# A change to a kernel

A Trainium2 kernel in Tile for eight cores. Each change is traced through the code before it is run; then its result is given, and at the end why.

## The inputs

From the reference program:

~~~python
kernel_name = 'mk_seq_postln_d1_jaxref_r4_fb3145'
~~~

The reference program's inputs, by name, type and shape, before any split over the cores:

~~~text
L0_attn_hidden_states: bfloat16 [8, 2048, 256]
L0_attn_in_proj_w: bfloat16 [1024, 256]
L0_attn_conv1d_w: bfloat16 [512, 4]
L0_attn_conv1d_b: bfloat16 [512]
L0_attn_x_proj_w: bfloat16 [48, 512]
L0_attn_dt_proj_w: bfloat16 [512, 16]
L0_attn_dt_proj_b: bfloat16 [512]
L0_attn_A_log: bfloat16 [512, 16]
L0_attn_D_param: bfloat16 [512]
L0_attn_out_proj_w: bfloat16 [256, 512]
L0_ffn_gate_w: bfloat16 [8, 256]
L0_ffn_ln_w: bfloat16 [256]
L0_ffn_ln_b: bfloat16 [256]
L0_ffn_fc1s: bfloat16 [8, 1024, 256]
L0_ffn_b1s: bfloat16 [8, 1024]
L0_ffn_fc2s: bfloat16 [8, 256, 1024]
L0_ffn_b2s: bfloat16 [8, 256]
~~~

## The kernel

This version passes the check below. Parts that the changes do not touch are left out, as marked.

~~~python
from concourse import mybir
import concourse.bass as bass
from concourse.libnrt import PhysicalAddress, get_dma_mask_from_physical, logical_to_physical_core_id
from concourse.masks import make_identity
from concourse.kernels.custom_comms.mesh import tile_mesh_allgather_device, tile_mesh_alltoall_device
F32 = mybir.dt.float32
BF = mybir.dt.bfloat16
I32 = mybir.dt.int32
AF = mybir.ActivationFunctionType
OP = mybir.AluOpType
AX = mybir.AxisListType
ET = mybir.EngineType
PSUM = bass.MemoryType.PSUM
DRAM = bass.MemoryType.DRAM
L, DM, DI, NS = 2048, 256, 512, 16
T = 1024
NCH = T // 128
NE, FF, CAP = 8, 1024, 32
KTOP = 2048.0
EPS = 1e-5
NTH = 7
BASE, SIZE = (0, 12), (12, 4)
GROUPS = [list(range(8))]
def input_shard_spec():
    return {"L0_attn_hidden_states": (("core_a", "core_b", "hbm"), None, None)}
def kernel(tc, ins, outs):
    nc = tc.nc
    I = {k[3:]: v for k, v in ins.items()}
    hid = I["attn_hidden_states"][0]
    with tc.tile_pool(name="const", bufs=1) as cp, tc.tile_pool(name="dram", bufs=1, space=DRAM) as dp:
        ident = cp.tile([128, 128], BF, name="ident")
        make_identity(nc, ident[:])
        xr = cp.tile([128, 16, 264], F32, name="xr")
        yb = cp.tile([128, 16, 256], BF, name="yb")
        st = cp.tile([128, 16, 2], F32, name="st")
        qv = cp.tile([128, 16, 8], F32, name="qv")
        sc = cp.tile([128, 16, 8], F32, name="sc")
        gsb = cp.tile([128, 8], F32, name="gsb")
        ones = cp.tile([128, 128], BF, name="ones")
        nc.vector.memset(ones[:], 1.0)
        mhalf = cp.tile([128, NCH], F32, name="mhalf")
        nc.gpsimd.memset(mhalf[:], -0.5)
        def rsqrt(out, v):
            n = out.shape[1]
            nc.gpsimd.tensor_scalar(out, v, EPS, None, OP.add)
            nc.gpsimd.tensor_tensor(out, out, mhalf[:, 0:n].unsqueeze(2), OP.pow)
        iot = cp.tile([128, CAP, 8], BF, name="iot")
        nc.gpsimd.iota(iot[:], [[1, CAP], [0, 8]], base=0, channel_multiplier=0, allow_small_or_imprecise_dtypes=True)
        tri = cp.tile([128, 128], BF, name="tri")
        nc.gpsimd.affine_select(tri[:], ones[:], pattern=[[1, 128]], compare_op=OP.is_gt, fill=0.0, base=0, channel_multiplier=-1)
        onef = cp.tile([128, 128], F32, name="onef")
        nc.gpsimd.memset(onef[:], 1.0)
        jt, j78, kt, th0, dt8 = (cp.tile([128, NTH], F32, name=k) for k in ("jt", "j78", "kt", "th0", "dt8"))
        for j in range(NTH):
            nc.gpsimd.memset(jt[:, j:j + 1], j + 1.0)
            nc.gpsimd.memset(j78[:, j:j + 1], (j + 1.0) * 7.0 / 8.0)
            nc.gpsimd.memset(kt[:, j:j + 1], 16384.0 - (KTOP if j < 4 else 2 * KTOP))
            nc.gpsimd.memset(th0[:, j:j + 1], 8.0 ** -(j + 1))
            nc.gpsimd.memset(dt8[:, j:j + 1], 8.0 ** -(j + 1) - (8.0 ** -(j + 2) if j < NTH - 1 else 0.0))
        fc1d = dp.tile([8, 128, 2, 1024], BF, name="fc1d")
        fc2d = dp.tile([8, 128, 8, 256], BF, name="fc2d")
        def ln1(h):
            sl = slice(h * NCH, (h + 1) * NCH)
            m, v = st[:, sl, 0:1], st[:, sl, 1:2]
            q, w1, q2, nb, q22, nb2 = (qv[:, sl, i:i + 1] for i in range(6))
            V = nc.vector
            B3 = [128, NCH, 8]
            lt = sc[:, sl, :]
            V.tensor_tensor(lt, gsb[:].unsqueeze(1).broadcast_to(B3), m.broadcast_to(B3), OP.mult)
            V.tensor_tensor(lt, xr[:, sl, 256:264], lt, OP.subtract)
            V.tensor_tensor(lt, lt, q.broadcast_to(B3), OP.mult)
            V.tensor_reduce(w1, lt, AX.X, OP.max)
            V.tensor_tensor(lt, lt, w1.broadcast_to(B3), OP.subtract)
            nc.scalar.activation(lt, lt, AF.Exp)
            V.tensor_reduce(w1, lt, AX.X, OP.add)
            V.reciprocal(w1, w1)
            V.tensor_tensor(lt, lt, w1.broadcast_to(B3), OP.mult)
            yield
            V.tensor_tensor(w1, q, q, OP.mult)
            V.tensor_tensor(w1, w1, v, OP.mult)
            rsqrt(w1, w1)
            yield
            yield
            yield
            V.tensor_tensor(q2, q, w1, OP.mult)
            V.scalar_tensor_tensor(nb, m, -1.0, q2, OP.mult, OP.mult)
            V.tensor_scalar(q22, q, 2.0, None, OP.mult)
            V.scalar_tensor_tensor(nb2, m, -1.0, q22, OP.mult, OP.mult)
            yield
            for c in range(h * NCH, (h + 1) * NCH):
                nc.scalar.activation(yb[:, c, :], xr[:, c, 0:256], AF.Identity, bias=qv[:, c, 3:4], scale=qv[:, c, 2:3])
                nc.scalar.activation(xr[:, c, 0:256], xr[:, c, 0:256], AF.Identity, bias=qv[:, c, 5:6], scale=qv[:, c, 4:5])
                yield
        with tc.tile_pool(name="mw", bufs=1) as mw, \
             tc.tile_pool(name="mm", bufs=2) as mm, \
             tc.tile_pool(name="mps", bufs=2, space=PSUM) as ps, \
             tc.tile_pool(name="yps", bufs=1, space=PSUM) as yps:
            winT = mw.tile([128, 2, 1024], BF, name="winT")
            nc.sync.dma_start_transpose(out=winT[:, :, 0:512], in_=I["attn_in_proj_w"][0:512, :])
            hTs = []
            for h in range(2):
                hT = mm.tile([128, 2, T], BF, name="hT")
                hTs.append(hT)
            nc.sync.dma_start_transpose(out=hTs[0][:], in_=hid[0:T, :])
            nc.sync.dma_start_transpose(out=winT[:, :, 512:1024], in_=I["attn_in_proj_w"][512:1024, :])
            xpT = mw.tile([128, 4, 48], BF, name="xpT")
            nc.sync.dma_start_transpose(out=xpT[:], in_=I["attn_x_proj_w"][:, :])
            wo = mw.tile([128, 4, 272], BF, name="wo")
            nc.sync.dma_start_transpose(out=wo[:, :, 0:256], in_=I["attn_out_proj_w"][:, :])
            nc.sync.dma_start_transpose(out=hTs[1][:], in_=hid[T:2 * T, :])
            cwb = mw.tile([128, 4, 4], BF, name="cwb")
            nc.scalar.dma_start(out=cwb[:], in_=I["attn_conv1d_w"].rearrange("(t p) k -> p t k", p=128))
            vb = mw.tile([128, 3, 4], BF, name="vb")
# ... lines 114 to 116 left out
            dtwn = mw.tile([128, 4, 16], BF, name="dtwn")
            nc.scalar.dma_start(out=dtwn[:], in_=I["attn_dt_proj_w"].rearrange("(t p) k -> p t k", p=128))
            alb = mw.tile([128, 4, 16], BF, name="alb")
            nc.scalar.dma_start(out=alb[:], in_=I["attn_A_log"].rearrange("(t p) k -> p t k", p=128))
            gwn = mw.tile([8, 256], BF, name="gwn")
            nc.scalar.dma_start(out=gwn[:], in_=I["ffn_gate_w"][:, :])
            won = mm.tile([128, 2, 1024], BF, name="wst", bufs=1)[:, :, 0:512]
            nc.scalar.dma_start(out=won, in_=I["attn_out_proj_w"].rearrange("(k p) d -> p k d", p=128))
            cwf = mw.tile([128, 4, 4], F32, name="cwf")
            nc.vector.tensor_copy(cwf[:], cwb[:])
            dgw = mw.tile([128, 4, 4, 128], BF, name="dgw")
            for d in range(4):
                for k in range(4):
                    nc.vector.tensor_scalar(dgw[:, d, k, :], ident[:], cwf[:, d, k:k + 1], None, OP.mult)
            vf = mw.tile([128, 3, 4], F32, name="vf")
            nc.vector.tensor_copy(vf[:], vb[:])
            negA = mw.tile([128, 4, 16], F32, name="negA")
            nc.scalar.activation(negA[:], alb[:], AF.Exp)
            nc.vector.tensor_scalar(negA[:], negA[:], -1.0, None, OP.mult)
            dgD = mw.tile([128, 4, 128], BF, name="dgD")
            dtwT = mw.tile([16, 512], BF, name="dtwT")
            gT = mw.tile([128, 2, 8], BF, name="gT")
            xcar = mw.tile([128, 4, 3], BF, name="xcar")
            hcar = mw.tile([128, 64], F32, name="hcar")
            crow = [dp.tile([16, T], BF, name=f"crow{h}") for h in range(2)]
            warm = ps.tile([128, 512], F32, name="warm", tag="misc")
            for i in range(28):
                nc.tensor.matmul(warm[:, 0:128], ident[:], ident[:], start=True, stop=True)
            def setup_small():
                tp = ps.tile([128, 512], BF, name="tp", tag="misc")
                for d in range(4):
                    nc.tensor.transpose(tp[0:16, d * 128:(d + 1) * 128], dtwn[:, d, :], ident[:])
                nc.vector.tensor_copy(dtwT[:], tp[0:16, 0:512])
            def setup_gate():
                for d in range(4):
                    nc.vector.tensor_scalar(dgD[:, d, :], ident[:], vf[:, 2, d:d + 1], None, OP.mult)
                tp = ps.tile([128, 512], BF, name="tp", tag="misc")
                for k in range(2):
                    nc.tensor.transpose(tp[:, k * 8:(k + 1) * 8], gwn[:, k * 128:(k + 1) * 128], ident[0:8, 0:8])
                nc.vector.tensor_copy(gT[:], tp[:, 0:16].rearrange("p (k e) -> p k e", k=2))
                tg = ps.tile([128, 512], F32, name="tg", tag="misc")
                for d in range(4):
                    for k in range(2):
                        nc.tensor.matmul(tg[:, d * 8:(d + 1) * 8], won[:, k, d * 128:(d + 1) * 128], gT[:, k, :], start=(k == 0), stop=(k == 1))
                for k in range(2):
                    nc.tensor.matmul(tg[:, 32:40], ones[:], gT[:, k, :], start=(k == 0), stop=(k == 1))
                nc.vector.tensor_copy(wo[:, :, 256:264], tg[:, 0:32].rearrange("p (k e) -> p k e", k=4))
                nc.vector.tensor_copy(gsb[:], tg[:, 32:40])
            S = {}
            def proj(h, fill, evac):
                if h == 0:
                    p = ps.tile([128, T], F32, name="bu")
                    for nb in range(2):
                        fill(p[:, nb * 512:(nb + 1) * 512], nb)
                    evac(p[:], slice(0, T))
                else:
                    for nb in range(2):
                        p = ps.tile([128, 512], F32, name="p", tag="misc")
                        fill(p[:], nb)
                        evac(p[:], slice(nb * 512, (nb + 1) * 512))
            def prologue(h):
                hT = hTs[h]
                direct = h == 0
                A = nc.scalar
                xpre = mm.tile([128, 4, T + 4], BF, name="xpre", bufs=1)
                if h == 0:
                    nc.vector.memset(xpre[:, :, 0:3], 0.0)
                else:
                    A.copy(xpre[:, :, 0:3], xcar[:])
                for et in range(4):
                    def fill(p, nb):
                        for k in range(2):
                            nc.tensor.matmul(p, winT[:, k, et * 128:(et + 1) * 128], hT[:, k, nb * 512:(nb + 1) * 512], start=(k == 0), stop=(k == 1))
                    def evac(p, sl):
                        o = xpre[:, et, 3 + sl.start:3 + sl.stop]
                        if h == 0 and et % 2 == 1:
                            nc.vector.tensor_copy(o, p)
                        else:
                            A.copy(o, p)
                    proj(h, fill, evac)
                    yield 7 + et
                if h == 0:
                    nc.vector.tensor_copy(xcar[:], xpre[:, :, T:T + 3])
                us, szs, deltas, xdts, dgB = [], [], [], [], []
                def do_conv(d):
                    u = mm.tile([128, T], BF, name="u", bufs=7)
                    us.append(u)
                    def fill(p, nb):
                        for k in range(4):
                            nc.tensor.matmul(p, dgw[:, d, k, :], xpre[:, d, k + nb * 512:k + nb * 512 + 512], start=(k == 0), stop=(k == 3))
                    def evac(p, sl):
                        A.activation(u[:, sl], p, AF.Silu if direct else AF.Identity, bias=vf[:, 0, d:d + 1])
                    proj(h, fill, evac)
                def do_z(d, silu):
                    sz = mm.tile([128, T], BF, name="sz", bufs=6)
                    szs.append(sz)
                    def fill(p, nb):
                        for k in range(2):
                            nc.tensor.matmul(p, winT[:, k, 512 + d * 128:512 + (d + 1) * 128], hT[:, k, nb * 512:(nb + 1) * 512], start=(k == 0), stop=(k == 1))
                    def evac(p, sl):
                        if silu:
                            A.activation(sz[:, sl], p, AF.Silu)
                        else:
                            A.copy(sz[:, sl], p)
                    proj(h if silu else 1, fill, evac)
                def silus(ts):
                    for t in ts:
                        A.activation(t[:], t[:], AF.Silu)
                if direct:
                    for d in range(4):
                        do_conv(d)
                    do_z(0, True)
                else:
                    for d in range(3):
                        do_conv(d)
                        yield (11, 13, 15)[d]
                    silus(us[0:2])
                    yield 18
                    do_conv(3)
                    yield 20
                    silus(us[2:4])
                    yield 24
                xd = mm.tile([48, T], BF, name="xd", bufs=1)
                def fill(p, nb):
                    for d in range(4):
                        nc.tensor.matmul(p[0:48, :], xpT[:, d, :], us[d][:, nb * 512:(nb + 1) * 512], start=(d == 0), stop=(d == 3))
                def evac(p, sl):
                    if h == 0:
                        for nb in range(2):
                            nc.vector.tensor_copy(xd[:, nb * 512:(nb + 1) * 512], p[0:48, nb * 512:(nb + 1) * 512])
                    else:
                        A.copy(xd[:, sl], p[0:48, :])
                proj(h, fill, evac)
                yield 25
                if h == 0:
                    setup_small()
                nc.sync.dma_start(out=crow[h][:], in_=xd[32:48, :])
                bt = mm.tile([128, NCH, 16, 2], BF, name="bt", bufs=2)
                p = ps.tile([128, 512], F32, name="p", tag="misc")
                for c in range(NCH):
                    for d in range(4):
                        nc.tensor.matmul(p[:, c * 16:(c + 1) * 16], us[d][:, c * 128:(c + 1) * 128], xpT[:, d, 16:32], start=(d == 0), stop=(d == 3))
                A.copy(bt[:], p[:, 0:NCH * 16].rearrange("p (c n) -> p c n", n=16).unsqueeze(3).broadcast_to([128, NCH, 16, 2]))
                yield 26
                def do_dt(d):
                    dl = mm.tile([128, T], F32, name="dl", bufs=6)
                    deltas.append(dl)
                    def fill(p, nb):
                        nc.tensor.matmul(p, dtwT[:, d * 128:(d + 1) * 128], xd[0:16, nb * 512:(nb + 1) * 512], start=True, stop=True)
                    def evac(p, sl):
                        A.activation(dl[:, sl], p, AF.Softplus if direct else AF.Identity, bias=vf[:, 1, d:d + 1])
                    proj(h, fill, evac)
                def do_xdt(d):
                    xdt = mm.tile([128, T], BF, name="xdt")
                    (nc.vector if h == 0 else nc.gpsimd).tensor_tensor(xdt[:], deltas[d][:], us[d][:], OP.mult)
                    xt = mm.tile([128, NCH, 128], BF, name="xt", bufs=6)
                    nc.sync.dma_start_transpose(out=xt[:], in_=xdt[:])
                    xdts.append(xt)
                def do_dgB(n):
                    t = mm.tile([128, NCH, 128], BF, name="dgB", bufs=17)
                    D4 = [128, NCH, 64, 2]
                    nc.vector.tensor_tensor(t[:].rearrange("p c (t i) -> p c t i", i=2), ident[:].rearrange("p (t i) -> p t i", i=2).unsqueeze(1).broadcast_to(D4), bt[:, :, n, :].unsqueeze(2).broadcast_to(D4), OP.mult)
                    dgB.append(t)
                S[h] = (us, szs, deltas, xdts, dgB, do_dgB)
                if direct:
                    do_z(1, True)
                    for d in range(4):
                        do_dt(d)
                        do_xdt(d)
                    yield 1
                    do_z(2, False)
                    yield 2
                    do_z(3, False)
                    yield 4
                    silus(szs[2:4])
                    yield 0
                else:
                    do_dt(0)
                    yield 27
                    do_dt(1)
                    yield 29
                    def plus(d):
                        for t in deltas[d:d + 2]:
                            A.activation(t[:], t[:], AF.Softplus)
                    plus(0)
                    yield 31
                    do_xdt(0)
                    yield 32
                    do_z(0, False)
                    yield 33
                    do_z(1, False)
                    yield 34
                    silus(szs[0:2])
                    yield 37
                    do_xdt(1)
                    do_dt(2)
                    yield 38
                    do_dt(3)
                    yield 40
                    plus(2)
                    yield 43
                    do_z(2, False)
                    yield 44
                    do_z(3, False)
                    yield 45
                    do_xdt(2)
                    yield 46
                    silus(szs[2:4])
                    yield 49
                    do_xdt(3)
            def outproj(h, ozs):
                hT = hTs[h]
                for c in range(NCH):
                    if h == 1 and c % 2 == 1:
                        p = ps.tile([128, T], F32, name="bu")
                    else:
                        p = ps.tile([128, 512], F32, name="p", tag="misc")
                    sl = slice(c * 128, (c + 1) * 128)
                    for k in range(2):
                        nc.tensor.matmul(p[:, k * 128:(k + 1) * 128], hT[:, k, sl], ident[:], start=(k == 0), stop=False)
                    for k in range(2):
                        nc.tensor.matmul(p[:, 256:264], hT[:, k, sl], gT[:, k, :], start=False, stop=False)
                    for d in range(4):
                        nc.tensor.matmul(p[:, 0:264], ozs[d][:, sl], wo[:, d, 0:264], start=False, stop=(d == 3))
                    cg = h * NCH + c
                    nc.scalar.copy(xr[:, cg, :], p[:, 0:264])
                    b6 = mm.tile([128, 6], F32, name="b6")
                    nc.vector.bn_stats(b6[:], p[:, 0:256])
                    nc.vector.bn_aggr(st[:, cg, :], b6[:])
                    if c % 4 == 3:
                        rsqrt(qv[:, cg - 3:cg + 1, 0:1], st[:, cg - 3:cg + 1, 1:2])
                    yield
                yield
                yield
            def stage_weights():
                for e in range(8):
                    s1 = mm.tile([128, 2, 1024], BF, name="wst", bufs=1)
                    nc.sync.dma_start_transpose(out=s1[:], in_=I["ffn_fc1s"][e])
                    yield
                    nc.sync.dma_start(out=fc1d[e], in_=s1[:])
                    yield
                    s2 = mm.tile([128, 8, 256], BF, name="wst", bufs=1)
                    nc.sync.dma_start_transpose(out=s2[:], in_=I["ffn_fc2s"][e])
                    yield
                    nc.sync.dma_start(out=fc2d[e], in_=s2[:])
                    yield
            OZ = [[], []]
            live = {}
            def feed(i):
                h, d, n = i // 64, i // 16 % 4, i % 16
                us, szs, deltas, xdts, dgB, do_dgB = S[h]
                cb = mm.tile([128, T], BF, name="cb", bufs=3)
                nc.sync.dma_start(out=cb[:], in_=crow[h][n:n + 1, :].partition_broadcast(128))
                dA = mm.tile([128, T], F32, name="dA", bufs=4)
                nc.scalar.activation(dA[:], deltas[d][:], AF.Exp, scale=negA[:, d, n:n + 1])
                live[i] = [cb, dA]
            def fill(i):
                h, d, n = i // 64, i // 16 % 4, i % 16
                xdts, dgB = S[h][3], S[h][4]
                bu = ps.tile([128, T], F32, name="bu")
                for c in range(NCH):
                    nc.tensor.matmul(bu[:, c * 128:(c + 1) * 128], xdts[d][:, c, :], dgB[n][:, c, :], start=True, stop=True)
                live[i].append(bu)
            def scan(i):
                h, j = i // 64, i % 64
                cb, dA, bu = live[i]
                hh = mm.tile([128, T], BF, name="hh", bufs=3)
                nc.vector.tensor_tensor_scan(hh[:], dA[:], bu[:], 0.0 if h == 0 else hcar[:, j:j + 1], OP.mult, OP.add)
                if h == 0:
                    nc.gpsimd.tensor_copy(hcar[:, j:j + 1], hh[:, T - 1:T])
                gg = mm.tile([128, T], BF, name="gg", bufs=3)
                nc.gpsimd.tensor_tensor(gg[:], hh[:], cb[:], OP.mult)
                live[i] = gg
            def gather_y(i):
                h, d, n = i // 64, i // 16 % 4, i % 16
                us, szs = S[h][0], S[h][1]
                if n == 0:
                    live["y"] = yps.tile([128, T], F32, name="y")
                y, gg = live["y"], live.pop(i)
                for nb in range(2):
                    nc.tensor.matmul(y[:, nb * 512:(nb + 1) * 512], ident[:], gg[:, nb * 512:(nb + 1) * 512], start=(n == 0), stop=False)
                if n == 15:
                    for nb in range(2):
                        nc.tensor.matmul(y[:, nb * 512:(nb + 1) * 512], dgD[:, d, :], us[d][:, nb * 512:(nb + 1) * 512], start=False, stop=True)
                    oz = mm.tile([128, T], BF, name="oz", bufs=4)
                    nc.vector.tensor_tensor(oz[:], szs[d][:], y[:], OP.mult)
                    OZ[h].append(oz)
            def step(g):
                if g is not None:
                    next(g, None)
            def tail0():
                yield from outproj(0, OZ[0])
                yield from ln1(0)
            with tc.manual_schedule(engines={ET.Activation, ET.PE, ET.DVE, ET.Pool, ET.SP}):
                pro0, pro1, wts, t0 = prologue(0), prologue(1), stage_weights(), tail0()
                while len(S) == 0 or len(S[0][3]) < 4:
                    next(pro0)
                S[0][5](0)
                S[0][5](1)
                feed(0)
                feed(1)
                fill(0)
                setup_gate()
                hold, hold0 = 6, 1
                for i in range(130):
                    if i + 2 < 16:
                        S[0][5](i + 2)
# ... lines 424 to 427 left out
                    if i + 1 < 128:
                        fill(i + 1)
                    if i < 128:
                        scan(i)
                    if i >= 2:
                        gather_y(i - 2)
                    if hold0 <= i:
                        hold0 = next(pro0, 999) or 0
                    if hold <= i:
                        hold = next(pro1, 999) or 0
                    if i >= 70:
                        step(t0)
                    if i % 4 == 3:
# ... lines 441 to 447 left out
        with tc.tile_pool(name="ew", bufs=1) as ew, \
             tc.tile_pool(name="em", bufs=2) as em, \
             tc.tile_pool(name="eps", bufs=1, space=PSUM) as ps:
            fc1 = [ew.tile([128, 2, 1024], BF, name=f"fc1_{e}") for e in range(8)]
            fc2 = [ew.tile([128, 8, 256], BF, name=f"fc2_{e}") for e in range(8)]
            loads = [(t[e], dr[e]) for e in range(8) for t, dr in ((fc1, fc1d), (fc2, fc2d))]
            for t, dr in loads[:2]:
                nc.sync.dma_start(out=t[:], in_=dr)
            l1 = ln1(1)
            next(l1)
            se = ew.tile([128, 8, 16], F32, name="se")
            nc.vector.tensor_copy(se[:], sc[:].rearrange("p c e -> p e c"))
            al = ew.tile([128, 8, 16], F32, name="al")
            tile_mesh_alltoall_device(tc, al[:], se[:], replica_groups=GROUPS)
            og = [ew.tile([128, 8, 1024], BF, name=f"og{i}") for i in range(2)]
            lwb = ew.tile([128, 2, 2], BF, name="lwb")
            with nc.allow_non_contiguous_dma(reason="small vectors"):
                nc.sync.dma_start(out=lwb[:, 0, :], in_=I["ffn_ln_w"].rearrange("(t p) -> p t", p=128))
                nc.sync.dma_start(out=lwb[:, 1, :], in_=I["ffn_ln_b"].rearrange("(t p) -> p t", p=128))
            lw = ew.tile([128, 2, 2], F32, name="lw")
            nc.gpsimd.tensor_copy(lw[:], lwb[:])
            b1n = ew.tile([64, 128], BF, name="b1n")
            nc.sync.dma_start(out=b1n[:], in_=I["ffn_b1s"].rearrange("e (k p) -> (e k) p", p=128))
            b1 = ew.tile([128, 64], F32, name="b1")
            tpb = ps.tile([128, 512], BF, name="tpb", tag="pz", bufs=3)
            nc.tensor.transpose(tpb[:, 0:64], b1n[:], ident[0:64, 0:64])
            nc.scalar.copy(b1[:], tpb[:, 0:64])
            b2 = ew.tile([128, 8, 256], BF, name="b2")
            scb = ew.tile([128, 16, 8], BF, name="scb")
            nc.gpsimd.tensor_copy(scb[:], sc[:])
            mark = dp.tile([2, 16], F32, name="mark")
            hold_loads = tc.manual_schedule(engines={ET.SP})
            hold_loads.__enter__()
            nc.sync.dma_start(out=mark[0:1, :], in_=al[0:1, 0, :])
            nc.sync.dma_start(out=b2[:], in_=I["ffn_b2s"].rearrange("e d -> (e d)").unsqueeze(0).partition_broadcast(128))
            for t, dr in loads[2:13]:
                nc.sync.dma_start(out=t[:], in_=dr)
            alf = al[:].rearrange("p r c -> p (r c)")
            lo = ew.tile([128, 1], F32, name="lo")
            wd = ew.tile([128, 1], F32, name="wd")
            gs = ew.tile([128, 1], F32, name="gs")
            base = ew.tile([128, NTH], F32, name="base")
            jks = [ew.tile([128, 128], BF, name=f"jk{j}") for j in range(NTH + 1)]
            ge = ew.tile([128, NTH], F32, name="ge")
# ... lines 492 to 494 left out
            for it in range(8):
                cn = em.tile([128, NTH], F32, name="cn")
                for j in range(4, NTH):
                    nc.scalar.activation(jks[j][:], alf, AF.Sign, bias=th[:, j:j + 1], scale=-1.0, accum_out=cn[:, j:j + 1])
                for j in range(4):
                    nc.vector.tensor_scalar(jks[j][:], alf, th[:, j:j + 1], 0.0, OP.is_lt, OP.add, accum_out=cn[:, j:j + 1])
                if it == 1:
                    nc.vector.tensor_scalar(wd[:], lo[:], 7.0 / 8.0, None, OP.mult)
                elif it > 1:
                    nc.vector.scalar_tensor_tensor(lo[:], gs[:], wd[:, 0:1], lo[:], OP.mult, OP.add)
                    nc.vector.tensor_scalar(wd[:], wd[:], 1.0 / 8.0, None, OP.mult)
                if 1 <= it < 7:
                    nc.vector.tensor_scalar(gs[:], wd[:], 1.0 / 8.0, None, OP.mult)
                    nc.vector.tensor_scalar(base[:], jt[:], gs[:, 0:1], lo[:, 0:1], OP.mult, OP.add)
                pc = ps.tile([128, NTH], F32, name="pc", tag="py", bufs=2)
                nc.tensor.matmul(pc[:], onef[:], cn[:], start=True, stop=True)
                if it == 0:
                    nc.vector.scalar_tensor_tensor(ge[:], pc[:], 1.0, kt[:], OP.mult, OP.is_le)
                    nc.vector.scalar_tensor_tensor(jks[NTH][:, 0:NTH], ge[:], 1.0, dt8[:], OP.mult, OP.mult, accum_out=lo[:])
                    th = em.tile([128, NTH], F32, name="th")
                    nc.vector.tensor_scalar(th[:], j78[:], lo[:, 0:1], lo[:, 0:1], OP.mult, OP.add)
                else:
                    nc.vector.scalar_tensor_tensor(ge[:], pc[:], 1.0, kt[:], OP.mult, OP.is_le, accum_out=gs[:])
                    if it < 7:
                        th = em.tile([128, NTH], F32, name="th")
# ... lines 520 to 527 left out
            tha = ew.tile([128, 8, 1], F32, name="tha")
# ... lines 529 to 533 left out
            mk = ew.tile([128, 16, 8], BF, name="mk")
            nc.vector.tensor_tensor(mk[:], sc[:], tha[:].rearrange("p e o -> p o e").broadcast_to([128, 16, 8]), OP.is_ge)
            pp = ps.tile([128, 256], F32, name="pp", tag="pz", bufs=3)
# ... lines 537 to 539 left out
            mxc = ew.tile([128, 1], F32, name="mxc")
            nc.vector.tensor_reduce(mxc[:], pp[:, 128:256], AX.X, OP.max)
            mxi = ew.tile([128, 1], I32, name="mxi")
            nc.vector.tensor_copy(mxi[:], mxc[:])
            warm = ps.tile([128, 512], F32, name="warm", tag="pf", bufs=3)
            for i in range(14):
                nc.tensor.matmul(warm[:, 0:128], ident[:], mkf, start=True, stop=True)
            pos = ew.tile([128, 16, 8], F32, name="pos")
            nc.vector.tensor_scalar(pos[:], mk[:], -1000.0, 1000.0, OP.mult, OP.add)
            nc.vector.tensor_tensor(pos[:], pos[:], pp[:, 0:128].rearrange("p (c e) -> p c e", e=8), OP.add)
            gl = ew.tile([128, 1], F32, name="gl")
            rz = ew.tile([128, 1], F32, name="rz")
            nc.gpsimd.tensor_copy(rz[:], mxc[:])
            s2 = ew.tile([128, 16, 2], F32, name="s2")
            rs = ew.tile([128, 16, 2], F32, name="rs")
            ohw = ew.tile([128, 2, 16, CAP, 8], BF, name="ohw")
            oh, wh = ohw[:, 0], ohw[:, 1]
            og = [t[:] for t in og] + [ohw[:].rearrange("p a c j e -> p (a c j e)").rearrange("p (r f) -> p r f", r=8)]
            def tables(out, slot):
                S4 = [128, 4, CAP, 8]
                pb = em.tile([128, 4, 8], BF, name="pb")
                nc.vector.tensor_copy(pb[:], slot)
                nc.vector.tensor_tensor(out, pb[:].unsqueeze(2).broadcast_to(S4), iot[:].unsqueeze(1).broadcast_to(S4), OP.is_equal)
            def weigh(out, hot, score):
                S4 = [128, 4, CAP, 8]
                nc.vector.tensor_tensor(out, hot, score.unsqueeze(2).broadcast_to(S4), OP.mult)
            def gather(rows, hot, xt, act, c2s):
                for c2 in c2s:
                    for k in range(2):
                        p = ps.tile([128, 2, CAP, 8], F32, name="pg", tag="pf" if act and k == 1 else "pz", bufs=3)
                        for cc in range(2):
                            c = c2 * 2 + cc
                            nc.tensor.matmul(p[:, cc].rearrange("p j e -> p (j e)"), rows[:, c, k * 128:(k + 1) * 128], hot[:, c].rearrange("p j e -> p (j e)"), start=True, stop=True)
                        o = xt[:, k, :, c2 * 2:c2 * 2 + 2, :].rearrange("p e c j -> p c j e")
                        if act and k == 1:
                            nc.scalar.activation(o, p[:], AF.Identity, bias=lw[:, 1, k:k + 1], scale=lw[:, 0, k:k + 1])
                        else:
                            nc.vector.tensor_scalar(o, p[:], lw[:, 0, k:k + 1], lw[:, 1, k:k + 1], OP.mult, OP.add)
            def flip(hot, wT):
                p = ps.tile([128, 8, 128], BF, name="pw", tag="pz", bufs=3)
                for e in range(8):
                    nc.tensor.transpose(p[:, e, :], hot[:, :, :, e].rearrange("p c j -> p (c j)"), ident[:])
                nc.vector.tensor_copy(wT, p[:])
            def up(e, xt, hx, f0, nf):
                n = hx.shape[2]
                p = ps.tile([128, 512], F32, name="pf", tag="pf", bufs=3)
                for f in range(f0, f0 + nf):
                    for k in range(2):
                        nc.tensor.matmul(p[:, (f - f0) * n:(f - f0 + 1) * n], fc1[e][:, k, f * 128:(f + 1) * 128], xt[:, k, e].rearrange("p c j -> p (c j)"), start=(k == 0), stop=(k == 1))
                for f in range(f0, f0 + nf):
                    nc.scalar.activation(hx[:, f, :], p[:, (f - f0) * n:(f - f0 + 1) * n], AF.Gelu_apprx_tanh, bias=b1[:, e * 8 + f:e * 8 + f + 1])
            def down(e, hx, ys):
                for s in range(ys.shape[1]):
                    p = ps.tile([128, 512], F32, name="py", tag="py", bufs=2)
                    for f in range(8):
                        nc.tensor.matmul(p[:, 0:256], hx[:, f, s * 128:(s + 1) * 128], fc2[e][:, f, :], start=(f == 0), stop=(f == 7))
                        if f % 4 == 3:
                            yield
                    nc.vector.tensor_tensor(ys[:, s, e, :], p[:, 0:256], b2[:, e, :], OP.add)
            def combine(c0, wT, ys, pair):
                pz = [ps.tile([128, 512], F32, name="pz", tag="pz", bufs=3) for _ in range(2)]
                for e in range(8):
                    for cc in (pair, pair + 1):
                        r = slice(cc * 32, (cc + 1) * 32)
                        nc.tensor.matmul(pz[cc - pair][:, 0:256], wT[r, e, :], ys[r, e, :], start=(e == 0), stop=(e == 7), tile_position=(cc * 32, 0))
                for cc in (pair, pair + 1):
                    row = xr[:, bass.ds(c0 + cc, 1), 0:256]
                    nc.vector.tensor_tensor(row, row, pz[cc - pair][:, 0:256].unsqueeze(1), OP.add)
            xts = [ew.tile([128, 2, 8, SIZE[g], CAP], BF, name=f"xt{g}") for g in range(2)]
            wTs = [ew.tile([128, SIZE[g] // 4, 8, 128], BF, name=f"wT{g}") for g in range(2)]
            yss = [ew.tile([128, SIZE[g] // 4, 8, 256], BF, name=f"ys{g}") for g in range(2)]
            def experts():
                with tc.manual_schedule(engines={ET.PE, ET.Activation, ET.DVE}):
# ... lines 613 to 623 left out
                    for u in range(17):
# ... lines 625 to 628 left out
                        if u < 16:
                            g, e = divmod(u, 8)
                            hxs[u] = em.tile([128, 8, SIZE[g] * CAP], BF, name="hx")
# ... lines 632 to 666 left out
            def spill(c0):
# ... lines 668 to 675 left out
                for e in range(8):
                    hx = em.tile([128, 8, 4 * CAP], BF, name="hx")
# ... lines 678 to 683 left out
            def to_first(cc, recv, dst, src):
                for arm in tc.SwitchCoreId([ET.Pool], n=128):
                    r = arm.logical % 8
                    first = logical_to_physical_core_id(arm.logical - r)
                    pa = PhysicalAddress.from_phys(first)
                    cc.remote_dma(dst[:, r, :], src, remote_sem=recv, pid=pa.pnc, routing_id=pa.rid,
                                  dma_engine_mask=get_dma_mask_from_physical(arm.pa.phys, first))
                    if r == 0:
                        n = sum(bin(get_dma_mask_from_physical(logical_to_physical_core_id(arm.logical + q), first)).count("1") for q in range(8))
                        cc.wait_inc(recv, n, acquire=[dst])
            def slots(k):
                return tc.collective(replica_groups=GROUPS, shared_outs=og if k == 6 else og[0:1], sems=k, stream="out", alternate_barrier_sems=True)
            def moments(c0):
                for c in (c0, c0 + 1):
                    b6 = em.tile([128, 6], F32, name="b6")
                    nc.vector.bn_stats(b6[:], xr[:, c, 0:256])
                    nc.vector.bn_aggr(s2[:, c, :], b6[:])
                rsqrt(rs[:, c0:c0 + 2, 0:1], s2[:, c0:c0 + 2, 1:2])
            def finish(c0, dst, cc, recv, early):
                r2, n2 = rs[:, c0:c0 + 2, 0:1], rs[:, c0:c0 + 2, 1:2]
                nc.vector.scalar_tensor_tensor(n2, s2[:, c0:c0 + 2, 0:1], -1.0, r2, OP.mult, OP.mult)
                ob = em.tile([128, 2, 256], BF, name="ob", bufs=3)
                nc.vector.tensor_scalar(ob[:, 0, :], xr[:, c0, 0:256], r2[:, 0], n2[:, 0], OP.mult, OP.add)
                if early:
                    nc.gpsimd.tensor_scalar(ob[:, 1, :], xr[:, c0 + 1, 0:256], r2[:, 1], n2[:, 1], OP.mult, OP.add)
                else:
                    nc.scalar.activation(ob[:, 1, :], xr[:, c0 + 1, 0:256], AF.Identity, bias=n2[:, 1], scale=r2[:, 1])
                to_first(cc, recv, dst, ob[:].rearrange("p c d -> p (c d)"))
                for r in range(8):
                    nc.sync.dma_start(out=outs[0][r, c0 * 128:(c0 + 2) * 128, :].rearrange("(c p) d -> p c d", p=128), in_=dst[:, r, :].rearrange("p (c d) -> p c d", d=256))
            pos2 = ew.tile([128, 16, 8], F32, name="pos2")
# ... lines 715 to 728 left out
~~~

## The check

Each version is built for the chip and then run in the instruction-level simulator with its race detector on. The run must end, and the outputs must be finite and agree with the reference within bounds. A version can fail by a data race, a semaphore race, a deadlock, NaN or inf, wrong values, a read of memory that it has not written, or a refusal by the build. The simulator fills memory that was never written with NaN and refuses most reads of bytes that still belong to an earlier tile. Tile gives a tile its slot at its first write; tiles of one tag take their slots in the order in which the code first writes them, while other ready work may be reordered; a deadlock over slots is found when the kernel is built.

## Change 1, to the kernel above

~~~diff
--- before.py
+++ after.py
@@ -125,7 +125,7 @@
             cwf = mw.tile([128, 4, 4], F32, name="cwf")
             nc.vector.tensor_copy(cwf[:], cwb[:])
             dgw = mw.tile([128, 4, 4, 128], BF, name="dgw")
-            for d in range(4):
+            for d in range(1, 4):
                 for k in range(4):
                     nc.vector.tensor_scalar(dgw[:, d, k, :], ident[:], cwf[:, d, k:k + 1], None, OP.mult)
             vf = mw.tile([128, 3, 4], F32, name="vf")
@@ -139,9 +139,10 @@
             xcar = mw.tile([128, 4, 3], BF, name="xcar")
             hcar = mw.tile([128, 64], F32, name="hcar")
             crow = [dp.tile([16, T], BF, name=f"crow{h}") for h in range(2)]
-            warm = ps.tile([128, 512], F32, name="warm", tag="misc")
-            for i in range(28):
-                nc.tensor.matmul(warm[:, 0:128], ident[:], ident[:], start=True, stop=True)
+            def warm_up():
+                warm = ps.tile([128, 512], F32, name="warm", tag="misc")
+                for i in range(40):
+                    nc.tensor.matmul(warm[:, 0:128], ident[:], ident[:], start=True, stop=True)
             def setup_small():
                 tp = ps.tile([128, 512], BF, name="tp", tag="misc")
                 for d in range(4):
@@ -149,7 +150,7 @@
                 nc.vector.tensor_copy(dtwT[:], tp[0:16, 0:512])
             def setup_gate():
                 for d in range(4):
-                    nc.vector.tensor_scalar(dgD[:, d, :], ident[:], vf[:, 2, d:d + 1], None, OP.mult)
+                    nc.gpsimd.tensor_scalar(dgD[:, d, :], ident[:], vf[:, 2, d:d + 1], None, OP.mult)
                 tp = ps.tile([128, 512], BF, name="tp", tag="misc")
                 for k in range(2):
                     nc.tensor.transpose(tp[:, k * 8:(k + 1) * 8], gwn[:, k * 128:(k + 1) * 128], ident[0:8, 0:8])
@@ -163,8 +164,8 @@
                 nc.vector.tensor_copy(wo[:, :, 256:264], tg[:, 0:32].rearrange("p (k e) -> p k e", k=4))
                 nc.vector.tensor_copy(gsb[:], tg[:, 32:40])
             S = {}
-            def proj(h, fill, evac):
-                if h == 0:
+            def proj(wide, fill, evac):
+                if wide:
                     p = ps.tile([128, T], F32, name="bu")
                     for nb in range(2):
                         fill(p[:, nb * 512:(nb + 1) * 512], nb)
@@ -188,13 +189,10 @@
                         for k in range(2):
                             nc.tensor.matmul(p, winT[:, k, et * 128:(et + 1) * 128], hT[:, k, nb * 512:(nb + 1) * 512], start=(k == 0), stop=(k == 1))
                     def evac(p, sl):
-                        o = xpre[:, et, 3 + sl.start:3 + sl.stop]
-                        if h == 0 and et % 2 == 1:
-                            nc.vector.tensor_copy(o, p)
-                        else:
-                            A.copy(o, p)
-                    proj(h, fill, evac)
-                    yield 7 + et
+                        A.copy(xpre[:, et, 3 + sl.start:3 + sl.stop], p)
+                    proj(direct, fill, evac)
+                    if not direct:
+                        yield 27 + et
                 if h == 0:
                     nc.vector.tensor_copy(xcar[:], xpre[:, :, T:T + 3])
                 us, szs, deltas, xdts, dgB = [], [], [], [], []
@@ -206,36 +204,44 @@
                             nc.tensor.matmul(p, dgw[:, d, k, :], xpre[:, d, k + nb * 512:k + nb * 512 + 512], start=(k == 0), stop=(k == 3))
                     def evac(p, sl):
                         A.activation(u[:, sl], p, AF.Silu if direct else AF.Identity, bias=vf[:, 0, d:d + 1])
-                    proj(h, fill, evac)
-                def do_z(d, silu):
+                    proj(direct, fill, evac)
+                def conv_by_taps(d):
+                    u = mm.tile([128, T], BF, name="u", bufs=7)
+                    us.append(u)
+                    acc = mm.tile([128, T], F32, name="dA", bufs=4)
+                    nc.vector.tensor_scalar(acc[:], xpre[:, d, 0:T], cwf[:, d, 0:1], vf[:, 0, d:d + 1], OP.mult, OP.add)
+                    for k in range(1, 4):
+                        nc.vector.scalar_tensor_tensor(acc[:], xpre[:, d, k:k + T], cwf[:, d, k:k + 1], acc[:], OP.mult, OP.add)
+                    return u, acc
+                def do_z(d):
                     sz = mm.tile([128, T], BF, name="sz", bufs=6)
                     szs.append(sz)
                     def fill(p, nb):
                         for k in range(2):
                             nc.tensor.matmul(p, winT[:, k, 512 + d * 128:512 + (d + 1) * 128], hT[:, k, nb * 512:(nb + 1) * 512], start=(k == 0), stop=(k == 1))
                     def evac(p, sl):
-                        if silu:
-                            A.activation(sz[:, sl], p, AF.Silu)
-                        else:
-                            A.copy(sz[:, sl], p)
-                    proj(h if silu else 1, fill, evac)
+                        A.copy(sz[:, sl], p)
+                    proj(False, fill, evac)
                 def silus(ts):
                     for t in ts:
                         A.activation(t[:], t[:], AF.Silu)
                 if direct:
-                    for d in range(4):
+                    setup_small()
+                    u, acc = conv_by_taps(0)
+                    for d in range(1, 4):
                         do_conv(d)
-                    do_z(0, True)
+                        if d == 1:
+                            A.activation(u[:], acc[:], AF.Silu)
                 else:
                     for d in range(3):
                         do_conv(d)
-                        yield (11, 13, 15)[d]
+                        yield (31, 32, 34)[d]
                     silus(us[0:2])
-                    yield 18
+                    yield 36
                     do_conv(3)
-                    yield 20
+                    yield 38
                     silus(us[2:4])
-                    yield 24
+                    yield 41
                 xd = mm.tile([48, T], BF, name="xd", bufs=1)
                 def fill(p, nb):
                     for d in range(4):
@@ -246,10 +252,9 @@
                             nc.vector.tensor_copy(xd[:, nb * 512:(nb + 1) * 512], p[0:48, nb * 512:(nb + 1) * 512])
                     else:
                         A.copy(xd[:, sl], p[0:48, :])
-                proj(h, fill, evac)
-                yield 25
-                if h == 0:
-                    setup_small()
+                proj(direct, fill, evac)
+                if not direct:
+                    yield 42
                 nc.sync.dma_start(out=crow[h][:], in_=xd[32:48, :])
                 bt = mm.tile([128, NCH, 16, 2], BF, name="bt", bufs=2)
                 p = ps.tile([128, 512], F32, name="p", tag="misc")
@@ -257,20 +262,28 @@
                     for d in range(4):
                         nc.tensor.matmul(p[:, c * 16:(c + 1) * 16], us[d][:, c * 128:(c + 1) * 128], xpT[:, d, 16:32], start=(d == 0), stop=(d == 3))
                 A.copy(bt[:], p[:, 0:NCH * 16].rearrange("p (c n) -> p c n", n=16).unsqueeze(3).broadcast_to([128, NCH, 16, 2]))
-                yield 26
-                def do_dt(d):
+                if not direct:
+                    yield 43
+                def do_dt(d, now=False):
                     dl = mm.tile([128, T], F32, name="dl", bufs=6)
                     deltas.append(dl)
                     def fill(p, nb):
                         nc.tensor.matmul(p, dtwT[:, d * 128:(d + 1) * 128], xd[0:16, nb * 512:(nb + 1) * 512], start=True, stop=True)
                     def evac(p, sl):
-                        A.activation(dl[:, sl], p, AF.Softplus if direct else AF.Identity, bias=vf[:, 1, d:d + 1])
-                    proj(h, fill, evac)
+                        A.activation(dl[:, sl], p, AF.Softplus if now else AF.Identity, bias=vf[:, 1, d:d + 1])
+                    proj(now, fill, evac)
                 def do_xdt(d):
                     xdt = mm.tile([128, T], BF, name="xdt")
-                    (nc.vector if h == 0 else nc.gpsimd).tensor_tensor(xdt[:], deltas[d][:], us[d][:], OP.mult)
+                    first = direct and d == 0
+                    (nc.vector if first else nc.gpsimd).tensor_tensor(xdt[:], deltas[d][:], us[d][:], OP.mult)
                     xt = mm.tile([128, NCH, 128], BF, name="xt", bufs=6)
-                    nc.sync.dma_start_transpose(out=xt[:], in_=xdt[:])
+                    if first:
+                        tp = ps.tile([128, NCH, 128], BF, name="tp", tag="misc")
+                        for c in range(NCH):
+                            nc.tensor.transpose(tp[:, c, :], xdt[:, c * 128:(c + 1) * 128], ident[:])
+                        nc.vector.tensor_copy(xt[:], tp[:])
+                    else:
+                        nc.sync.dma_start_transpose(out=xt[:], in_=xdt[:])
                     xdts.append(xt)
                 def do_dgB(n):
                     t = mm.tile([128, NCH, 128], BF, name="dgB", bufs=17)
@@ -278,52 +291,76 @@
                     nc.vector.tensor_tensor(t[:].rearrange("p c (t i) -> p c t i", i=2), ident[:].rearrange("p (t i) -> p t i", i=2).unsqueeze(1).broadcast_to(D4), bt[:, :, n, :].unsqueeze(2).broadcast_to(D4), OP.mult)
                     dgB.append(t)
                 S[h] = (us, szs, deltas, xdts, dgB, do_dgB)
+                def plus(ds):
+                    for d in ds:
+                        A.activation(deltas[d][:], deltas[d][:], AF.Softplus)
                 if direct:
-                    do_z(1, True)
-                    for d in range(4):
-                        do_dt(d)
-                        do_xdt(d)
+                    do_dt(0, True)
+                    do_dgB(0)
+                    do_xdt(0)
+                    do_dgB(1)
                     yield 1
-                    do_z(2, False)
+                    do_dt(1)
                     yield 2
-                    do_z(3, False)
-                    yield 4
+                    setup_gate()
+                    yield 3
+                    plus([1])
+                    yield 5
+                    do_xdt(1)
+                    yield 6
+                    do_z(0)
+                    yield 7
+                    do_z(1)
+                    yield 9
+                    silus(szs[0:2])
+                    yield 12
+                    do_dt(2)
+                    yield 13
+                    do_dt(3)
+                    yield 15
+                    plus([2, 3])
+                    yield 18
+                    do_xdt(2)
+                    yield 19
+                    do_xdt(3)
+                    yield 20
+                    do_z(2)
+                    yield 21
+                    do_z(3)
+                    yield 23
                     silus(szs[2:4])
-                    yield 0
                 else:
                     do_dt(0)
-                    yield 27
+                    yield 44
                     do_dt(1)
-                    yield 29
-                    def plus(d):
-                        for t in deltas[d:d + 2]:
-                            A.activation(t[:], t[:], AF.Softplus)
-                    plus(0)
-                    yield 31
+                    yield 46
+                    plus([0, 1])
+                    yield 49
                     do_xdt(0)
-                    yield 32
-                    do_z(0, False)
-                    yield 33
-                    do_z(1, False)
-                    yield 34
+                    yield 50
+                    do_xdt(1)
+                    yield 51
+                    do_z(0)
+                    yield 52
+                    do_z(1)
+                    yield 54
                     silus(szs[0:2])
-                    yield 37
-                    do_xdt(1)
+                    yield 56
                     do_dt(2)
-                    yield 38
+                    yield 57
                     do_dt(3)
-                    yield 40
-                    plus(2)
-                    yield 43
-                    do_z(2, False)
-                    yield 44
-                    do_z(3, False)
-                    yield 45
+                    yield 59
+                    plus([2, 3])
+                    yield 62
                     do_xdt(2)
-                    yield 46
+                    yield 63
+                    do_xdt(3)
+                    yield 65
+                    do_z(2)
+                    yield 66
+                    do_z(3)
+                    yield 68
                     silus(szs[2:4])
-                    yield 49
-                    do_xdt(3)
             def outproj(h, ozs):
                 hT = hTs[h]
                 for c in range(NCH):
@@ -409,15 +446,12 @@
                 yield from ln1(0)
             with tc.manual_schedule(engines={ET.Activation, ET.PE, ET.DVE, ET.Pool, ET.SP}):
                 pro0, pro1, wts, t0 = prologue(0), prologue(1), stage_weights(), tail0()
-                while len(S) == 0 or len(S[0][3]) < 4:
-                    next(pro0)
-                S[0][5](0)
-                S[0][5](1)
+                warm_up()
+                hold0 = next(pro0)
                 feed(0)
                 feed(1)
                 fill(0)
-                setup_gate()
-                hold, hold0 = 6, 1
+                hold = 26
                 for i in range(130):
                     if i + 2 < 16:
                         S[0][5](i + 2)
@@ -432,9 +466,9 @@
                     if i >= 2:
                         gather_y(i - 2)
                     if hold0 <= i:
-                        hold0 = next(pro0, 999) or 0
+                        hold0 = next(pro0, 999)
                     if hold <= i:
-                        hold = next(pro1, 999) or 0
+                        hold = next(pro1, 999)
                     if i >= 70:
                         step(t0)
                     if i % 4 == 3:
~~~

### Trace

1. Hunks, in order.
 - The `dgw` build loop runs `range(1, 4)` instead of `range(4)`.
 - `warm` moves into `warm_up()` with 40 matmuls (tag misc).
 - `dgD` is built on GpSimd.
 - `proj` takes a width flag: wide uses tag bu, otherwise misc.
 - The xpre evacuation is always on ScalarE, and the h=0 yields are dropped.
 - `conv_by_taps` is new (tags u and dA); `do_z` always goes through misc.
 - The direct branch calls `setup_small`, then taps for d=0 and `do_conv` for 1..3. The yields of h=1 are renumbered.
 - `do_dt` takes `now`; the first `do_xdt` transposes on PE through a misc bank.
 - The tails of both prologues are rescheduled, and `setup_gate` moves into pro0.
 - The driver runs `warm_up()`, one `next(pro0)`, and sets `hold = 26`; exhaustion now gives 999.

2. `dgw` bytes. The tile is `mw.tile([128, 4, 4, 128], BF, name="dgw")`. After the change d takes 1, 2, 3, so `dgw[:, 0, :, :]`, the first 4*128*2 = 1024 bytes per partition, is not written by this loop. Question: does anything still read it? The only reader is the fill in `do_conv`: `nc.tensor.matmul(p, dgw[:, d, k, :], xpre[:, d, ...])`. For h=0 the calls are `conv_by_taps(0)`, which reads `cwf`, and then `for d in range(1, 4): do_conv(d)`. So h=0 does not touch block 0.

3. For h=1, `direct = h == 0` is False, and the else branch has `for d in range(3): do_conv(d)`. Its first trip is `do_conv(0)`, reading `dgw[:, 0, k, :]` for k=0..3. No other hunk writes `dgw`: `setup_gate` writes `dgD`, `gT`, `wo[:, :, 256:264]` and `gsb`; `setup_small` writes `dtwT`. Lines 114 to 116 precede the tile's creation. The loop lines 424 to 427 and 441 to 447 are left out; the diff does not alter them, and in the version before the setup loop supplied all four blocks. This is a candidate failure, to be placed in time below.

4. Trip numbers of pro1. `hold = 26`. At i=26 the first `next(pro1)` does et=0 and yields 27; i=27 does et=1, i=28 et=2, i=29 et=3 and yields 30. At i=30 the generator passes on to `do_conv(0)`, with no condition around it. The four matmuls per half-row use `dgw[:, 0, 0..3, :]` as stationary operand. These bytes have no writer, so the simulator holds NaN there. The result goes through `A.activation(u[:, sl], p, AF.Identity, ...)` into us[0] of h=1, then into xd, B, C, delta and every output row of the second half.

5. Something could stop the build before that, so the slots come next. PSUM: misc 2 banks, bu 2 x 2 banks, y 2 banks, 8 in all. The new `tp` of `[128, NCH, 128]` BF is 8*128*2 = 2048 bytes, one bank, which fits the tag. The transposes write bf16 in even aligned runs, and the copy out is on VectorE, which may read PSUM at any dtype.

6. Tag u, 7 slots, 8 tiles. In h=0 u1 is first written before u0, since `if d == 1: A.activation(u[:], acc[:], AF.Silu)` follows `do_conv(1)`. The eighth u is h=1 `do_conv(3)`, at i=36 (yields 31, 32, 34, 36). Even if it must take u1's slot, u1's last read is `dgD[:, 1]` in `gather_y(31)` at i=33, earlier in the code. No cycle.

7. Tag dA, 4 slots: acc is written by VectorE and read once by the Silu, before `feed(0)`. The fourth feed's dA finds a slot, or waits for a Silu already ahead of it on ScalarE. Tags dl and sz have 6 slots: dl2 of h=1 comes at i=56, after dl0 of h=0 is last read by `feed(15)` at i=13; sz2 of h=1 comes at i=65, after `oz` d=0 at i=17. Tag xd has one slot: the h=1 write is at i=41, and the last `do_dt(3)` of h=0 is at i=13.

8. Readiness of h=0 data. pro0 trips: i=1 dt1, 2 gate, 3 softplus, 5 xdt1, 6 z0, 7 z1, 9 silu, 12 dt2, 13 dt3, 15 softplus, 18 xdt2, 19 xdt3, 20 z2, 21 z3, 23 silu. `feed(16)` is issued by about i=14 and needs deltas[1] from i=3; `fill(16)` at i=15 needs xdts[1] from i=5; `gather_y(15)` at i=17 needs szs[0] from i=9 and `dgD` from i=2; `fill(32)` at i=31 needs xdts[2] from i=18. Each has its writer earlier in the code, so Tile can order it.

9. h=1: S[1] is set at i=43, softplus at i=46, xdt0 at i=49, and `fill(64)` is at i=63. These are in time; the hidden lines that call `S[1][5]` cannot be checked.

10. `won` shares the single wst slot with `stage_weights`. Its readers in `setup_gate` are at i=2. The printed lines show `if i % 4 == 3:` after the hold0 step, whose body is left out; if it steps the weights, the first trip is i=3, after the readers.

11. Engine legality. `nc.gpsimd.tensor_scalar(dgD...)` has only SBUF operands; the Trainium skill's PSUM page forbids GpSimd PSUM alone. `conv_by_taps` uses two pointer scalars, `cwf` and `vf`, both F32, which satisfies the rule of the skill's VectorE page that two pointer scalars share a dtype. The PE transposes give xt[p, c, t] = xdt[t, c*128+p], the same layout as the DMA transpose.

12. Could block 0 be harmless, as zeros or old data? `mw` has bufs=1 and opens after only `cp` and `dp`, so no earlier SBUF pool left values there, and the kernel's own memory starts as NaN. The question of step 3 is therefore closed as a failure.

13. Weighing: the slots and orders that could be traced hold. The certain fault, on every schedule, is h=1 `do_conv(0)` at i=30 reading `dgw[:, 0]`, which `for d in range(1, 4)` no longer writes. NaN in the outputs would be its consequence, so E is the neighbouring label; the first event is the read of never-written memory. The forecast is a failure by G.

Verdict before the run: it reads memory that it has not written, or goes out of bounds (chance of passing: 3 in 100).

### Result

The version read memory that it had not written, or went out of bounds.

~~~text
concourse.bass_interp.WorkerFailure: Worker process crashed during simulation: 1 (exit code 1), 2 (exit code 1), 3 (exit code 1), 4 (exit code 1), 5 (exit code 1), 6 (exit code 1), 7 (exit code 1), 8 (exit code 1)
Worker 1 raised RuntimeError: Attempt to read data for sbuf tensor dgw_201 (id: 35) accessed memory that's uninitialized
(The other workers' errors are in this exception's `raised`, and on stderr.)
~~~

## Trying a fix

Steps 3 and 4 found this fault: the message's uninitialized tensor `dgw_201` is `dgw`, whose block 0 lost its writer and is still read by the second half's `do_conv(0)`. The repair must supply that block before trip 30; `setup_gate`, run at trip 2, keeps it out of the start.

~~~diff
--- before.py
+++ after.py
@@ -152,4 +152,5 @@
                 for d in range(4):
                     nc.gpsimd.tensor_scalar(dgD[:, d, :], ident[:], vf[:, 2, d:d + 1], None, OP.mult)
+                    nc.gpsimd.tensor_scalar(dgw[:, 0, d, :], ident[:], cwf[:, 0, d:d + 1], None, OP.mult)
                 tp = ps.tile([128, 512], BF, name="tp", tag="misc")
                 for k in range(2):
~~~

The loop over `d` in `setup_gate` runs four times, so it fills all four taps of `dgw[:, 0]` at trip 2, and Tile makes the matmuls of trip 30 wait for it. The operands are all in SBUF, and no slot or byte is added. The build already got through the slots. The remaining risk is a second fault in the rescheduled second half, where left-out driver lines cannot be checked; it weighs little. Chance of passing: 88 in 100.

The patched version passed the check.

The run confirms that the patched version finishes with outputs within bounds; it was not run on a chip. The patch cures the fault by supplying the four missing diagonals in `setup_gate`, and it takes no line of the change back. It adds four Pool instructions at trip 2, between the `dgD` blocks and ahead of the next trip's `gg`.

## Why change 1 failed

The rule comes from the check: an ordinary matmul's read of bytes that nothing has written, as here of `dgw[:, 0]`, is refused. In the first kernel `for d in range(4):` wrote all four blocks of `dgw` before either half ran a convolution, which protected the shared `do_conv`.

A chip would be harmed (not run): the code makes PE multiply by whatever SBUF held there, so the second half's convolution is wrong.

The trace in hindsight. Steps 2 to 4 decided it. Recounted, the pro1 trips (26 to 30, then 31, 32, 34, 36), the pro0 trips and the eight PSUM banks agree with the code. The result confirms the tile named in steps 2 to 4. Two details are false, and neither bears on the verdict. Step 1 says that exhaustion now gives 999, but `next(pro0, 999) or 0` gave 999 as well. Step 7 says that `acc` is read once, by the Silu, but the three `scalar_tensor_tensor` instructions of `conv_by_taps` read it too. Steps 8 and 7 place the feeds about two trips ahead, and step 10 the weight staging, by guess at left-out lines; step 9 says openly that the `S[1][5]` calls are hidden. The pass of the patched version, which keeps the same slots and trip numbers, shows that no fault the check can see lies there; it does not show where the left-out lines place these calls.

To carry over. When a change replaces one use of a precomputed table and trims the loop that builds it, look at every other caller of the old path, here the second half's `do_conv(0)`, and find who still writes the trimmed entries.
